# A change to a kernel

A Trainium2 kernel in Tile for eight cores. Each change is traced through the code before it is run; then its result is given, and at the end why.

## The inputs

From the reference program:

~~~python
kernel_name = 'mk_adj_resnorm_d1_adj_r2_1f7e69'
_drawn_inputs = setup_float32
def setup_float32(seed: int=0):
    np.random.seed(seed)
    _w = jnp.asarray
    def _rec_inputs():
        import jax
        import jax.numpy as jnp
        _gk = jax.random.key(0)
        x = -0.0001071 + 1.001 * jax.random.normal(jax.random.fold_in(_gk, 1), (8, 1500, 64), jnp.float32)
        _w = (1.0 + jnp.arange(1500, dtype=jnp.float32)) ** (-0.5)
        _w = _w / _w.mean()
        _pij = jnp.clip(0.0106667 * _w[:, None] * _w[None, :], 0.0, 1.0)
        _a = jax.random.uniform(jax.random.fold_in(_gk, 2), (8, 1500, 1500)) < _pij
        _af = _a.astype(jnp.float32)
        adj = _af
        return (x, adj)
    x, adj = _rec_inputs()
    def _L0_gnn_setup():
        import jax, jax.numpy as jnp
        import numpy as np
        B, N, F = (2, 1500, 64)
        H, OUT, ATT = (4, 16, 16)
        DENSITY = 0.01
        key = jax.random.key(0)
        ks = jax.random.split(key, 6)
        h = jax.random.normal(ks[0], (B, N, F), dtype=jnp.float32)
        a = (jax.random.uniform(ks[1], (B, N, N)) < DENSITY).astype(jnp.float32)
        glorot = lambda k, shape: jax.random.uniform(k, shape, jnp.float32, -1.0, 1.0) * jnp.sqrt(6.0 / (shape[-2] + shape[-1]))
        kernel = glorot(ks[2], (H, F, OUT))
        attention_kernel = glorot(ks[3], (H, F, ATT))
        attention_kernel_2 = glorot(ks[4], (H, F, ATT))
        bias = jax.random.normal(ks[5], (1, 1, H, OUT), dtype=jnp.float32) * 0.01
        return {'h': h, 'a': a, 'kernel': kernel, 'attention_kernel': attention_kernel, 'attention_kernel_2': attention_kernel_2, 'bias': bias}
    _L0_gnn_all = _L0_gnn_setup()
    _L0_gnn_in = {k: v for k, v in _L0_gnn_all.items() if k in ('kernel', 'attention_kernel', 'attention_kernel_2', 'bias')}
    del _L0_gnn_all
    return {'x': x, 'adj': adj, 'L0_gnn_kernel': _L0_gnn_in['kernel'], 'L0_gnn_attention_kernel': _L0_gnn_in['attention_kernel'], 'L0_gnn_attention_kernel_2': _L0_gnn_in['attention_kernel_2'], 'L0_gnn_bias': _L0_gnn_in['bias']}
def setup_float32(seed=0):
    import zlib
    import numpy as np
    out = dict(_drawn_inputs(seed))
    spreads = {}
    factors = {'L0_gnn_bias': 7.56}
    for name, (base, spread) in spreads.items():
        noise = np.random.default_rng([zlib.crc32(name.encode()), seed]).standard_normal(out[name].shape)
        drawn = base * np.exp(spread * noise) if base else spread * noise
        out[name] = jnp.asarray(drawn.astype(out[name].dtype))
    for name, factor in factors.items():
        out[name] = (out[name] * factor).astype(out[name].dtype)
    return out
def setup_inputs():
    return {k: jnp.asarray(v).astype(jnp.bfloat16) for k, v in setup_float32(0).items()}
~~~

## The kernel

This version passes the check below.

~~~python
import concourse.bass as bass
import concourse.tile as tile
from concourse import mybir
F32 = mybir.dt.float32
BF16 = mybir.dt.bfloat16
ACTF = mybir.ActivationFunctionType
OP = mybir.AluOpType
AX = mybir.AxisListType
ET = mybir.EngineType
N = 1500
NT = 12
CH = [(0, 464, 4), (464, 464, 4), (928, 444, 4), (1372, 128, 1)]
NC_ = len(CH)
MCH = [(0, 512), (512, 512), (1024, 476)]
MS = [min(128 * t, N - 128) for t in range(NT)]
PSC = 2.0 ** -11
ESC = 0.2 / PSC
def input_shard_spec():
    b = ("core_a", "core_b", "hbm")
    return {"x": (b, None, None), "adj": (b, None, None)}
def _units():
    return [(c, t, h) for c in range(NC_) for t in range(NT if c < 3 else NT // 4) for h in (0, 2, 1, 3)]
def kernel(tc, ins, outs):
    nc = tc.nc
    x, adj = ins["x"], ins["adj"]
    kern, k1, k2, bias = (ins["L0_gnn_kernel"], ins["L0_gnn_attention_kernel"],
                          ins["L0_gnn_attention_kernel_2"], ins["L0_gnn_bias"])
    out = outs[0]
    with (
        tc.sbuf_pool(name="const", bufs=1) as cp,
        tc.sbuf_pool(name="work", bufs=3) as wp,
        tc.sbuf_pool(name="fin", bufs=2) as fp,
        tc.psum_pool(name="zp", bufs=7) as zp,
        tc.psum_pool(name="ap", bufs=1) as ap_,
        tc.manual_schedule(engines={ET.PE, ET.Activation, ET.DVE}),
    ):
        xa = cp.tile([128, 3, 4, 64], BF16, name="xa")
        x3 = cp.tile([128, 1, 64], BF16, name="x3")
        xn = [xa[:, 0], xa[:, 1], xa[:, 2], x3[:]]
        ws = cp.tile([65, 4, 32], BF16, name="ws")
        wo = cp.tile([65, 4, 32], BF16, name="wo")
        wf = cp.tile([65, 4, 32], BF16, name="wf")
        nc.vector.memset(ws[:], 0.0)
        nc.vector.memset(wo[:], 0.0)
        nc.vector.memset(wf[:], 0.0)
        nc.sync.dma_start(out=xa[0:116, 0:2].rearrange("p c j f -> p c (j f)"),
                          in_=x[0, 0:928, :].rearrange("(c p j) f -> p c (j f)", c=2, j=4))
        nc.sync.dma_start(out=wo[0:64, :, 0:16], in_=k2[:, :, :].rearrange("h f d -> f h d"))
        nc.sync.dma_start(out=ws[0:64, :, 0:16], in_=k1[:, :, :].rearrange("h f d -> f h d"))
        nc.sync.dma_start(out=xa[0:111, 2], in_=x[0, 928:1372, :].rearrange("(p j) f -> p j f", j=4))
        nc.gpsimd.dma_start(out=x3[:, 0], in_=x[0, 1372:1500, :])
        nc.gpsimd.dma_start(out=wf[0:64, :, 0:16], in_=kern[:, :, :].rearrange("h f d -> f h d"))
        nc.gpsimd.dma_start(out=wf[64:65, :, 0:16], in_=bias[0, :, :, :])
        at = cp.tile([128, NT, 1376], BF16, name="at")
        at3 = cp.tile([128, NT, 128], BF16, name="at3")
        for n0, n1, cuts in ((0, 464, (0, 1, 4, 11)), (464, 928, (0, 11)), (928, 1376, (0, 11)), (1372, 1500, (0, 11))):
            dst = at3[:] if n0 == 1372 else at[:, :, n0:n1]
            for b0, b1 in zip(cuts[:-1], cuts[1:]):
                nc.sync.dma_start_transpose(out=dst[:, b0:b1], in_=adj[0, n0:n1, 128 * b0:128 * b1])
            nc.sync.dma_start_transpose(out=dst[:, 11:12], in_=adj[0, n0:n1, N - 128:N])
        warm = cp.tile([128, 512], BF16, name="warm")
        nc.vector.memset(warm[:], 0.0)
        idb = cp.tile([128, 128], BF16, name="idb")
        nc.gpsimd.memset(idb[:], 0.0)
        nc.gpsimd.affine_select(out=idb[:], in_=idb[:], compare_op=OP.not_equal, fill=1.0, base=0,
                                pattern=[[-1, 128]], channel_multiplier=1)
        cc4 = cp.tile([128, 4], F32, name="cc4")
        nc.gpsimd.memset(cc4[:], 0.0)
        nc.gpsimd.affine_select(out=cc4[:], in_=cc4[:], compare_op=OP.not_equal, fill=-1.0625, base=-16,
                                pattern=[[-32, 4]], channel_multiplier=1)
        ccol = cp.tile([128, 1], F32, name="ccol")
        nc.vector.reduce_sum(ccol[:], cc4[:], axis=AX.X)
        mask = [cp.tile([128, 1], F32, name=f"mask{i}") for i in range(2)]
        for i in range(2):
            for q in range(4):
                nc.vector.memset(mask[i][32 * q:32 * q + 32], 1.0 if q % 2 == i else 0.0)
        eshift = cp.tile([128, 1], F32, name="eshift")
        nc.vector.memset(eshift[:], ESC)
        epsc = cp.tile([128, 1], F32, name="epsc")
        nc.vector.memset(epsc[:], 1e-5)
        mhalf = cp.tile([128, 4], F32, name="mhalf")
        nc.vector.memset(mhalf[:], -0.5)
        nc.vector.memset(wo[64:65, :, 16:17], 1.0)
        nc.vector.memset(wf[64:65, :, 16:17], 1.0)
        xT = cp.tile([65, N], BF16, name="xT")
        for n0, w in ((0, 464), (464, 560), (1024, 476)):
            nc.vector.memset(xT[64:65, n0:n0 + w], 1.0)
        tb = cp.tile([65, 128], BF16, name="tb")
        fs1 = [cp.tile([128, 512], BF16, name=f"fs1{c}") for c in range(NC_)]
        fs2 = [cp.tile([128, 512], BF16, name=f"fs2{c}") for c in range(NC_)]
        fo = [[cp.tile([128, 512], BF16, name=f"fo{i}{c}") for c in range(3)] for i in range(2)]
        ft = [cp.tile([128, 4, 4, 32], BF16, name=f"ft{c}") for c in range(3)]
        res = [cp.tile([128, CH[c][2], 64], BF16, name=f"res{c}") for c in range(NC_)]
        for c in range(3):
            nc.gpsimd.memset(res[c][96:128], 0.0)
        fox = [cp.tile([128, 512], BF16, name=f"fox{c}") for c in range(3)]
        tl = cp.tile([128, 1], F32, name="tl")
        nc.scalar.activation(tl[:], epsc[:], ACTF.Exp, scale=-1.0)
        def flat(wt_):
            return wt_[:].rearrange("f h d -> f (h d)")
        def bank(shape, dtype, name):
            return zp.tile(shape, dtype, name=name, tag="z")
        wz = bank([128, 512], F32, "wz")
        def fill(n):
            for i in range(n):
                nc.tensor.matmul(wz[:], lhsT=warm[:, 0:128], rhs=warm[:], start=True, stop=True)
        fill(6)
        pta = bank([64, 2, 128], BF16, "pta")
        ptb = bank([64, 2, 128], BF16, "ptb")
        pt12 = ap_.tile([64, 2, 4, 128], BF16, name="pt12", tag="agg")
        def trx(c, pt, js):
            P = CH[c][1] // CH[c][2]
            for i, j in enumerate(js):
                nc.tensor.transpose(pt[:, i, 0:P], xn[c][0:P, j, :], idb[0:P, 0:P])
        def evx(eng, c, pt, js):
            n0, w, J = CH[c]
            o = xT[0:64, n0:n0 + w].rearrange("f (p j) -> f j p", j=J)[:, js[0]:js[-1] + 1]
            eng(o, pt[:, 0:len(js), 0:w // J])
        def proj(dst, w_, n0, w):
            nc.tensor.matmul(dst[:, 0:w], lhsT=flat(w_), rhs=xT[:, n0:n0 + w], start=True, stop=True)
        def mkfs2(c):
            w = CH[c][1]
            nc.gpsimd.tensor_scalar(fs2[c][:, 0:w], fs1[c][:, 0:w], 0.25, ccol[:], OP.mult, OP.add)
        trx(0, pta, (0, 1))
        trx(0, ptb, (2, 3))
        trx(1, pt12[:, 0], range(4))
        evx(nc.vector.tensor_copy, 0, pta, (0, 1))
        evx(nc.scalar.copy, 0, ptb, (2, 3))
        pp0 = bank([128, 512], F32, "pp0")
        pp1 = bank([128, 512], F32, "pp1")
        proj(pp0, ws, 0, 464)
        proj(pp1, wo, 0, 384)
        trx(2, pt12[:, 1], range(4))
        nc.scalar.mul(fs1[0][:, 0:464], pp0[:, 0:464], PSC)
        nc.vector.tensor_scalar_mul(fo[0][0][:, 0:128], pp1[:, 0:128], mask[0][:])
        nc.vector.tensor_scalar_mul(fo[1][0][:, 0:128], pp1[:, 0:128], mask[1][:])
        mkfs2(0)
        def late0():
            evx(nc.scalar.copy, 1, pt12[:, 0], range(4))
            proj(pp1[:, 384:512], wo, 384, 128)
            nc.scalar.activation(fo[0][0][:, 128:512], pp1[:, 128:512], ACTF.Copy, scale=mask[0][:])
            nc.scalar.activation(fo[1][0][:, 128:512], pp1[:, 128:512], ACTF.Copy, scale=mask[1][:])
            nc.vector.tensor_scalar_mul(tb[64:65, :], wf[64:65].rearrange("f h d -> f (h d)"), 1e-30)
        units = _units()
        U = len(units)
        S = U // 2
        first = {c: min(k for k, u in enumerate(units) if u[0] == c) // 2 for c in range(NC_)}
        last = {c: max(k for k, u in enumerate(units) if u[0] == c) // 2 for c in range(NC_)}
        onact = {k for k in range(U) if k % 9 == 4 and 18 < k and units[k][0] < 3
                 and k // 2 < last[units[k][0]] - 2}
        wd = [CH[0][1], CH[1][1], CH[2][1], 512]
        zt, wts = {}, {}
        agg = [None] * NC_
        asb = [None] * NC_
        pending = []
        def mslice(t):
            if t < 11:
                return t // 4, 128 * (t % 4)
            return 2, MS[11] - 1024
        def pieces(k):
            c, t, h = units[k]
            return [(0, t)] if c < 3 else [(128 * q, 4 * t + q) for q in range(4)]
        def ndup(k):
            return 1 if k < 4 or k >= 40 else 3 if k < 10 else 2
        def score(k, rhs, first_):
            c, t, h = units[k]
            w = CH[c][1]
            r = 64 * (h // 2)
            z = zt[k]
            return [dict(out=z[:, o:o + w], lhsT=fo[h % 2][mslice(q)[0]][r:r + 64, mslice(q)[1]:mslice(q)[1] + 128],
                         rhs=rhs[c][r:r + 64, 0:w], start=first_ and o == 0, stop=not first_ or c < 3,
                         skip_group_check=True) for o, q in pieces(k)]
        def issue(lists):
            for group in zip(*lists):
                for kw in group:
                    o = kw.pop("out")
                    nc.tensor.matmul(o, **kw)
        def emit_S(ks):
            for k in ks:
                zt[k] = bank([128, 512], F32, "z")
            for i in range(ndup(ks[0])):
                issue([score(k, fs1, True) for k in ks])
        def emit_S2(ks):
            issue([score(k, fs2, False) for k in ks])
        def amask(k):
            c, t, h = units[k]
            n0, w = CH[c][:2]
            if c < 3:
                return at[:, t, n0:n0 + w]
            return at3[:, 4 * t:4 * t + 4].rearrange("p q n -> p (q n)")
        def emit_relu(k):
            z = zt[k][:, 0:wd[units[k][0]]]
            if k in onact:
                nc.scalar.activation(z, z, ACTF.Relu)
            else:
                nc.vector.scalar_tensor_tensor(z, z, 0.0, amask(k), OP.max, OP.add)
        def emit_exp(k):
            c, t, h = units[k]
            w, W = CH[c][1], wd[c]
            z = zt[k]
            wt = wp.tile([128, 512], BF16, name="wt", tag="wt", bufs=24)
            if k in onact:
                w0 = wp.tile([128, 512], BF16, name="w0", tag="w0", bufs=3)
                nc.scalar.activation(w0[:, 0:W], z[:, 0:W], ACTF.Exp, scale=ESC, bias=eshift[:])
                nc.gpsimd.tensor_tensor(wt[:, 0:W], w0[:, 0:W], amask(k), OP.mult)
            else:
                nc.scalar.activation(wt[:, 0:W], z[:, 0:W], ACTF.Exp, scale=ESC)
            for o, q in pieces(k):
                pending.append((k, c, q, h, wt[:, o:o + w]))
        def special(what, c):
            if what == "T":
                z = bank([128, CH[c][2], 4, 32], BF16, "T")
                transT(c, z)
            elif what == "ft":
                z = bank([128, 512], F32, "pz")
                for q in range(4):
                    m0 = MS[4 * c + q]
                    nc.tensor.matmul(z[:, 128 * q:128 * q + 128], lhsT=xT[:, m0:m0 + 128], rhs=flat(wf),
                                     start=True, stop=True)
            elif what == "x":
                z = bank([64, 1, 128], BF16, "pt3")
                trx(3, z, (0,))
            elif what == "fo":
                z = bank([128, 512], F32, "pz")
                proj(z, wo, *MCH[c])
            else:
                z = bank([128, 512], F32, "pz")
                proj(z, ws, *CH[c][:2])
            return z
        def consume(what, c, z, p):
            if what == "T":
                fin_start(c, z)
                fin_rc(c)
                at_step(p + 1, lambda: fin_y(c, nc.gpsimd))
                at_step(p + 3, lambda: fin_stats(c))
                at_step(p + 4, lambda: (fin_out(c, nc.gpsimd), exchange(c)))
            elif what == "ft":
                nc.scalar.copy(ft[c][:].rearrange("p t h d -> p (t h d)"), z[:])
                if c == 2:
                    at_step(p + 1, lambda: nc.vector.memset(ft[2][0:36, 3], 0.0))
            elif what == "x":
                evx(nc.scalar.copy, 3, z, (0,))
            elif what == "fo":
                w = MCH[c][1]
                nc.scalar.copy(fox[c][:, 0:w], z[:, 0:w])
                for i in range(2):
                    at_step(p + 1 + i, lambda i=i: nc.vector.tensor_scalar_mul(fo[i][c][:, 0:w], fox[c][:, 0:w],
                                                                               mask[i][:]))
            else:
                w = CH[c][1]
                nc.scalar.mul(fs1[c][:, 0:w], z[:, 0:w], PSC)
                mkfs2(c)
        stage = {}
        def at_step(p, fn):
            stage.setdefault(p, []).append(fn)
        def emit_G(item):
            _, c, t, h, wv = item
            w = CH[c][1]
            if agg[c] is None:
                agg[c] = ap_.tile([128, 512], F32, name="agg", tag="agg")
                nc.tensor.matmul(agg[c][:, 0:w], lhsT=tb[64:65, :], rhs=xT[64:65, CH[c][0]:CH[c][0] + w], start=True, stop=False,
                                 skip_group_check=True)
            if t == 11:
                lhsT = ft[2][:, 3, h, :]
            else:
                lhsT = ft[t // 4][:, t % 4, h, :]
            nc.tensor.matmul(agg[c][32 * h:32 * h + 32, 0:w], lhsT=lhsT, rhs=wv, start=False,
                             stop=(t == NT - 1), skip_group_check=True)
        def emit_asb(c):
            w = CH[c][1]
            asb[c] = fp.tile([128, 512], BF16, name="asb")
            (nc.vector.tensor_copy if c == 3 else nc.scalar.copy)(asb[c][:, 0:w], agg[c][:, 0:w])
        def transT(c, T):
            n0, w, J = CH[c]
            for j in range(J):
                nc.tensor.transpose(T[0:w // J, j].rearrange("p h d -> p (h d)"),
                                    asb[c][:, 0:w].rearrange("q (p j) -> q j p", j=J)[:, j, :], idb[:])
        fin = {}
        def fin_start(c, T):
            P, J = CH[c][1] // CH[c][2], CH[c][2]
            f = fin[c] = dict(T=T, P=P, J=J)
            f["rc"] = fp.tile([128, 4 * J, 1], F32, name="rc")
            f["y"] = fp.tile([128, J, 64], F32, name="y")
            f["bs"] = fp.tile([128, J, 6], F32, name="bs")
            f["mv"] = fp.tile([128, J, 2], F32, name="mv")
            f["rs"] = fp.tile([128, J], F32, name="rs")
        def fin_rc(c):
            f = fin[c]
            P = f["P"]
            f["Tm"] = f["T"][0:P].rearrange("p j h d -> p (j h) d")
            nc.vector.reciprocal(f["rc"][0:P], f["Tm"][:, :, 16:17])
        def fin_y(c, eng):
            f = fin[c]
            P, y, J = f["P"], f["y"], f["J"]
            yv = y[0:P].rearrange("p j (h d) -> p (j h) d", h=4)
            nc.vector.scalar_tensor_tensor(yv, f["Tm"][:, :, 0:16], 0.0, f["rc"][0:P].broadcast_to((P, 4 * J, 16)),
                                           OP.max, OP.mult)
            eng.tensor_tensor(y[0:P], y[0:P], xn[c][0:P], OP.add)
        def fin_stats(c):
            f = fin[c]
            P = f["P"]
            for j in range(f["J"]):
                nc.vector.bn_stats(f["bs"][0:P, j], f["y"][0:P, j])
            for j in range(f["J"]):
                nc.vector.bn_aggr(f["mv"][0:P, j], f["bs"][0:P, j])
        def fin_out(c, eng):
            f = fin[c]
            P, y, mv, rs, J = f["P"], f["y"], f["mv"], f["rs"], f["J"]
            if c < 3:
                nc.gpsimd.tensor_tensor(rs[0:P], mv[0:P, :, 1], epsc[0:P].broadcast_to((P, J)), OP.add)
                nc.gpsimd.tensor_tensor(rs[0:P], rs[0:P], mhalf[0:P], OP.pow)
                eng.tensor_tensor(y[0:P], y[0:P], mv[0:P, :, 0:1].broadcast_to((P, J, 64)), OP.subtract)
                eng.tensor_tensor(res[c][0:P], y[0:P],
                                  rs[0:P].rearrange("p (j o) -> p j o", o=1).broadcast_to((P, J, 64)), OP.mult)
            else:
                nc.scalar.activation(rs[0:P], mv[0:P, :, 1], ACTF.Sqrt, bias=epsc[0:P])
                nc.vector.reciprocal(rs[0:P], rs[0:P])
                nc.vector.tensor_scalar(res[c][0:P, 0], y[0:P, 0], mv[0:P, 0, 0:1], rs[0:P], OP.subtract, OP.mult)
        every = [cp.tile([128, 8, 64 * CH[c][2]], BF16, name=f"every{c}") for c in range(NC_)]
        def exchange(c):
            n0, w, J = CH[c]
            with tc.collective(replica_groups=[list(range(8))], shared_outs=[every[c][:]], sems=1) as cc:
                (recv,) = cc.sems
                inc = cc.remote_dma_broadcast_einops(every[c][:], res[c][:].rearrange("p j d -> p (j d)"),
                                                     remote_sem=recv, repeat="R p f -> S p R f")
                cc.wait_inc(recv, inc, acquire=[every[c][:]])
            nc.sync.dma_start(out=out[:, n0:n0 + w, :].rearrange("b (p j) d -> p b (j d)", j=J),
                              in_=every[c][0:w // J])
        specials = {-1: ("ft", 0), 2: ("fo", 1), 4: ("ft", 1), 6: ("x", 3), 8: ("fo", 2), 11: ("ft", 2), 14: ("fs", 1),
                    17: ("fs", 2), 20: ("fs", 3)}
        specials.update({last[c] + 2: ("T", c) for c in range(3)})
        flushed = -1
        for p in range(3):
            emit_S([2 * p, 2 * p + 1])
            if p == 0:
                late0()
        at_step(1, lambda: evx(nc.vector.tensor_copy, 2, pt12[:, 1], range(4)))
        taken = {}
        def take(p):
            if p in specials:
                taken[p] = special(*specials[p])
        take(-1)
        for p in range(S + 3):
            ks = [2 * p, 2 * p + 1] if p < S else []
            for k in ks:
                if k not in onact:
                    emit_relu(k)
            for fn in stage.pop(p, []):
                fn()
            if ks:
                emit_S2(ks)
            for c in range(NC_):
                if flushed >= c and asb[c] is None and p >= last[c] + 2:
                    emit_asb(c)
            for k in (2 * p + 4, 2 * p + 5):
                if k in onact:
                    emit_relu(k)
            for k in ks:
                emit_exp(k)
            if p - 1 in taken:
                consume(*specials[p - 1], taken[p - 1], p)
            if p == S - 1:
                nc.scalar.activation(tl[:], eshift[:], ACTF.Sqrt)
            if p + 3 < S:
                emit_S([2 * p + 6, 2 * p + 7])
            take(p)
            def ready(it):
                return it[0] // 2 + (3 if it[0] in onact else 1) <= p and (it[1] == 0 or asb[it[1] - 1] is not None)
            if p > 0 and (p % 2 or any(last[c] < p <= last[c] + 3 for c in range(NC_))):
                n = 0
                while n < len(pending) and ready(pending[n]):
                    n += 1
                go = sorted(pending[:n], key=lambda it: (it[1], it[2], it[3]))
                del pending[:n]
                for it in go:
                    emit_G(it)
                    c = it[1]
                    if p > last[c] and it is [g for g in go if g[1] == c][-1] and not any(q[1] == c for q in pending):
                        flushed = c
        if asb[3] is None:
            emit_asb(3)
        T = bank([128, 1, 4, 32], BF16, "T")
        transT(3, T)
        fin_start(3, T)
        fin_rc(3)
        fin_y(3, nc.vector)
        fin_stats(3)
        fin_out(3, nc.vector)
        exchange(3)
~~~

## The check

Each version is built for the chip and then run in the instruction-level simulator with its race detector on. The run must end, and the outputs must be finite and agree with the reference within bounds. A version can fail by a data race, a semaphore race, a deadlock, NaN or inf, wrong values, a read of memory that it has not written, or a refusal by the build. The simulator fills memory that was never written with NaN and refuses most reads of bytes that still belong to an earlier tile. Tile gives a tile its slot at its first write; tiles of one tag take their slots in the order in which the code first writes them, while other ready work may be reordered; a deadlock over slots is found when the kernel is built.

## Change 1, to the kernel above

~~~diff
--- before.py
+++ after.py
@@ -98,7 +98,9 @@
         nc.scalar.activation(tl[:], epsc[:], ACTF.Exp, scale=-1.0)
         def flat(wt_):
             return wt_[:].rearrange("f h d -> f (h d)")
-        def bank(shape, dtype, name):
+        freed = []
+        def bank(shape, dtype, name, step=-1):
+            freed.append(step)
             return zp.tile(shape, dtype, name=name, tag="z")
         wz = bank([128, 512], F32, "wz")
         def fill(n):
@@ -177,7 +179,7 @@
                     nc.tensor.matmul(o, **kw)
         def emit_S(ks):
             for k in ks:
-                zt[k] = bank([128, 512], F32, "z")
+                zt[k] = bank([128, 512], F32, "z", k // 2)
             for i in range(ndup(ks[0])):
                 issue([score(k, fs1, True) for k in ks])
         def emit_S2(ks):
@@ -207,24 +209,24 @@
                 nc.scalar.activation(wt[:, 0:W], z[:, 0:W], ACTF.Exp, scale=ESC)
             for o, q in pieces(k):
                 pending.append((k, c, q, h, wt[:, o:o + w]))
-        def special(what, c):
+        def special(what, c, p):
             if what == "T":
-                z = bank([128, CH[c][2], 4, 32], BF16, "T")
+                z = bank([128, CH[c][2], 4, 32], BF16, "T", p + 1)
                 transT(c, z)
             elif what == "ft":
-                z = bank([128, 512], F32, "pz")
+                z = bank([128, 512], F32, "pz", p + 1)
                 for q in range(4):
                     m0 = MS[4 * c + q]
                     nc.tensor.matmul(z[:, 128 * q:128 * q + 128], lhsT=xT[:, m0:m0 + 128], rhs=flat(wf),
                                      start=True, stop=True)
             elif what == "x":
-                z = bank([64, 1, 128], BF16, "pt3")
+                z = bank([64, 1, 128], BF16, "pt3", p + 1)
                 trx(3, z, (0,))
             elif what == "fo":
-                z = bank([128, 512], F32, "pz")
+                z = bank([128, 512], F32, "pz", p + 1)
                 proj(z, wo, *MCH[c])
             else:
-                z = bank([128, 512], F32, "pz")
+                z = bank([128, 512], F32, "pz", p + 1)
                 proj(z, ws, *CH[c][:2])
             return z
         def consume(what, c, z, p):
@@ -330,15 +332,15 @@
                     17: ("fs", 2), 20: ("fs", 3)}
         specials.update({last[c] + 2: ("T", c) for c in range(3)})
         flushed = -1
-        for p in range(3):
-            emit_S([2 * p, 2 * p + 1])
-            if p == 0:
-                late0()
+        emit_S([0, 1])
+        late0()
+        emit_S([2, 3])
+        nxt = 4
         at_step(1, lambda: evx(nc.vector.tensor_copy, 2, pt12[:, 1], range(4)))
         taken = {}
         def take(p):
             if p in specials:
-                taken[p] = special(*specials[p])
+                taken[p] = special(*specials[p], p)
         take(-1)
         for p in range(S + 3):
             ks = [2 * p, 2 * p + 1] if p < S else []
@@ -352,7 +354,7 @@
             for c in range(NC_):
                 if flushed >= c and asb[c] is None and p >= last[c] + 2:
                     emit_asb(c)
-            for k in (2 * p + 4, 2 * p + 5):
+            for k in (2 * p + 2, 2 * p + 3):
                 if k in onact:
                     emit_relu(k)
             for k in ks:
@@ -361,8 +363,15 @@
                 consume(*specials[p - 1], taken[p - 1], p)
             if p == S - 1:
                 nc.scalar.activation(tl[:], eshift[:], ACTF.Sqrt)
-            if p + 3 < S:
-                emit_S([2 * p + 6, 2 * p + 7])
+            new = []
+            while nxt < U and nxt <= 2 * p + 7 and (freed[len(freed) + len(new) - 7] < p if len(new) < 7 else False):
+                new.append(nxt)
+                nxt += 1
+            while nxt < min(U, 2 * p + 4):
+                new.append(nxt)
+                nxt += 1
+            for i in range(0, len(new), 2):
+                emit_S(new[i:i + 2])
             take(p)
             def ready(it):
                 return it[0] // 2 + (3 if it[0] in onact else 1) <= p and (it[1] == 0 or asb[it[1] - 1] is not None)
~~~

### Trace

1. The hunks, in order.
 - `bank` gains `step` and appends it to `freed`; the tag "z" (7 PSUM banks) is unchanged.
 - `emit_S` tags its banks with `k // 2`.
 - `special` takes `p` and tags its bank `p + 1`.
 - The prologue emits units 0 to 3 instead of 0 to 5, `late0` still follows units 0 and 1, and `nxt = 4`.
 - `take` passes `p`.
 - The early Relu of `onact` units moves from `2p+4, 2p+5` to `2p+2, 2p+3`.
 - The fixed `emit_S([2p+6, 2p+7])` becomes a list `new` of variable length, cut into groups by `new[i:i + 2]`.

2. Prologue. `wz, pta, ptb, pp0, pp1` append five times -1, units 0 and 1 append 0,0, and units 2 and 3 append 1,1. `take(-1)` appends 0. `freed` therefore has 10 entries. `late0` still precedes the first reuse of a bank (unit 2 over `wz`), and `pp1` is not replaced before `late0` has used it. `freed` is read from index 3 on, so no index is negative.

3. Can a new bank wait for a tile whose PE work comes later in the code? The optional loop demands `freed[...-7] < p`. The tile seven back then had its `emit_exp`, or its `consume`, in an earlier step. The mandatory loop stops at `2p + 4` and would add only units of step p+1; four unit banks and one special fit in seven. This gives no slot cycle.

4. First trips.
 - p=0: indices 3 and 4 hold -1, index 5 holds 0, so `new=[4,5]` and nxt=6.
 - p=1: units 6,7, nxt=8.
 - p=2: indices 7,8,9 hold 1,1,0, so `new=[8,9,10]` and nxt=11; the special "fo" appends 3.
 - p=3: unit 11, nxt=12. p=4: 12,13, nxt=14, special 5. p=5: unit 14, nxt=15.
 - p=6: 15,16,17, nxt=18, special 7. p=7: nxt=20. p=8: nxt=22, special. p=9: 24. p=10: 26.
 - p=11: 26,27,28, nxt=29, special. p=12: nxt=30. p=13: 32. p=14: 34, special. p=15: 36. p=16: 38.
 - p=17: nxt=41, special. p=18: 42. p=19: 44. p=20: 46, special. p=21: 48. p=22: 50.
 Groups can now be single units or start at an odd unit.

5. Is an `onact` unit's Relu emitted before its `zt[k]` exists? Step p needs units to 2p+3, so nxt at the end of step p-1 must be at least 2p+4, that is nxt >= 2p+6 at the end of step p. The condition `18 < k` excludes early units. From p=6 on, the values above are all 2p+6 or 2p+7, for example 30 at p=12 and 42 at p=18. The name exists, and the code order is first score, Relu, then `emit_S2` one step later. This closes.

6. Does the lookahead read `fs1` or `fo` sooner? `nxt <= 2 * p + 7` caps it at the old bound of unit 2p+7, at the same place in the step. No operand is read earlier. This closes too.

7. Middle of the run, without specials.
 - p=23: indices 57,58,59 hold 22,22,21 and index 60 holds 23. `new=[50,51,52]` and nxt=53=2p+7.
 - p=24: indices 60,61 hold 23; `new=[53,54]`, nxt=55.
 - p=25: `new=[55,56]`, nxt=57; then "T" for chunk 0 (last[0]=23) appends 26.
 - p=26: index 65 holds 25, index 66 holds 26; `new=[57]`, nxt=58.
 - p=27: nxt=60. p=28: nxt=62.
 - p=29: indices 70,71,72 hold 28,26,28; `new=[62,63,64]`, nxt=65=2p+7.
 From there each step frees two banks and emits units 2p+5 and 2p+6. Groups begin at an odd unit.

8. The next special is "T" for chunk 1 (last[1]=47) at p=49. The same pattern repeats: nxt=105 at p=49, 106 at p=50, 108, 110, then 113=2·53+7 at p=53. The next is at p=73 (last[2]=71). So nxt=2p+7 for p=53 through 72.

9. Do odd groups matter inside `emit_S`? Units 47,48 or 95,96 would mix two chunks, but `pieces` returns one entry for every c < 3, each unit has its own bank, and `score` uses its own width. A group such as h=2 with h=1 only swaps the row halves 64 and 0, in different banks. These are harmless.

10. What about the border of chunk 2 and chunk 3? Chunks 0 to 2 have 48 units each, so unit 143 is (2, 11, 3) and unit 144 is (3, 0, 0). At p=69, nxt enters as 2·68+7=143. The seven-back steps are 68 and 68, then 69, so `new=[143,144]`, and `emit_S([143, 144])` is called.

11. `score(143, ...)` returns one dict. `score(144, ...)` returns four, from `[(128 * q, 4 * t + q) for q in range(4)]`, at columns 0, 128, 256 and 384. `issue` runs `for group in zip(*lists)`, and zip stops at the shorter list. Only column range 0:128 of `zt[144]` is written. The three matmuls for columns 128:512 are never emitted. `ndup(143)` is 1, and repetition would truncate the same way. In the old code the pair was 142,143 and then 144,145, of equal lengths.

12. Does another line fill columns 128:512 before they are read? `emit_S2` for 144,145 comes at p=72 after `emit_relu`. At p=72, `emit_relu(144)` takes `z = zt[k][:, 0:wd[3]]` with `wd[3] = 512`. Unit 144 is not in `onact`, which requires c < 3. So `nc.vector.scalar_tensor_tensor(z, z, 0.0, amask(k), OP.max, OP.add)` reads all 512 columns. The last 384 still hold what the bank's earlier tile left. No memset or matmul of this tile touches them; `start=True` at o=0 clears only bits, not data, as the Trainium skill's PSUM page states.

13. If that read were tolerated, the scores of unit 144 in three pieces would lack the `fs1` product and give wrong weights. That is a later symptom. Units 145 on are emitted in groups of chunk 3 only ([145,146] at p=70), four pieces each, and are whole.

14. Weighing: bank reuse, operand order and the moved Relu hold. The mixed group [143,144] follows from Python counts, so it happens on every schedule. The first thing met is the DVE read at step 72 of PSUM columns that this tile never wrote and that still belong to an earlier tile of tag "z". The forecast is a refused read.

Verdict before the run: it reads memory that it has not written, or goes out of bounds (chance of passing: 3 in 100).

### Result

The version read memory that it had not written, or went out of bounds.

~~~text
concourse.bass_interp.WorkerFailure: Worker process crashed during simulation: 1 (exit code 1), 3 (exit code 1), 5 (exit code 1), 6 (exit code 1), 7 (exit code 1), 8 (exit code 1)
Worker 1 raised RuntimeError: Attempt to read data for psum tensor z_1404 (id: 165) accessed memory that's potentially conflicting with
- pz_478 (line 104, id: 42)
- z_1028 (line 104, id: 114)
- z_1367 (line 104, 
~~~

## Trying a fix

Steps 10 to 12 found this: `z_1404`, likely unit 144's bank, still overlaps `pz_478`, `z_1028` and `z_1367`, where the printed message is cut. A repair must emit every unequal-length piece; `issue` serves both `emit_S` and `emit_S2`, and leaves the lookahead as changed.

~~~diff
--- before.py
+++ after.py
@@ -174,6 +174,6 @@
                          skip_group_check=True) for o, q in pieces(k)]
         def issue(lists):
-            for group in zip(*lists):
-                for kw in group:
+            for i in range(max(len(l) for l in lists)):
+                for kw in [l[i] for l in lists if i < len(l)]:
                     o = kw.pop("out")
                     nc.tensor.matmul(o, **kw)
~~~

For [143,144] the index now runs over four pieces, so all 512 columns of unit 144 are written before its Relu, and equal lengths keep their old order. Three more matmuls enter step 69, with no new bank. The risk is a bank cycle: at p=74 the T for chunk 2 counts as 74, yet `fin_y` reads it at step 75. Every reuse of that bank follows this read in the code, so the risk looks small. Chance of passing: 93 in 100.

The patched version passed the check.

The pass confirms that issuing unit 144's missing pieces removes the refused read; it says nothing of a chip, where the patched version was not run. The patch cures the fault and gives up no part of the change; groups of equal length keep their order. The forecast's risk about the T for chunk 2 was empty: that tile is made at p=73, and only four "z" tiles follow it, so with seven banks none of them has to wait for its bank.

## Why change 1 failed

The rule that decides the case is Python's `zip`, which the code calls and which stops at the shortest list; the refusal of another tile's bytes is the checker's rule. Before the change, fixed pairs starting at an even unit kept the chunk border at 144 between groups.

On hardware the values would be wrong too (not run). By the PSUM page, piece 0's `start` clears the whole bank's bits on the written quadrants. The later `start=False` products of `emit_S2` therefore overwrite columns 128:512, so the adjacency mask is lost there, beside the `fs1` product that was never issued.

The trace in hindsight. The forecast was right, and steps 10 to 12 decided it; they hold. The patched version keeps the whole changed lookahead, so its pass supports the doubts closed in steps 3, 5, 6 and 9: slot order, the moved Relu, operand order and odd groups. Step 13 is the same fault's later effect and goes with the repair.

To carry over. When a change regroups work that was issued in fixed pairs, find every group that straddles a boundary where the per-unit list length changes, and check whether a `zip` drops the longer list's tail.
